# A change to a kernel

A Trainium2 kernel in raw Bass. Each change is traced through the code before it is run; then its result is given, and at the end why.

## The inputs

From the reference program:

~~~python
kernel_name = 'mk_conv_seq_d2_conv_nchw512_r4_27cdda'
~~~

The reference program's inputs, by name, type and shape:

~~~text
x: float32 [4, 128, 16, 16]
L0_conv_w_qkv: float32 [384, 128, 1, 1]
L0_conv_w_dw: float32 [384, 1, 5, 5]
L0_conv_w_pw: float32 [384, 8, 1, 1]
L0_conv_w_proj: float32 [128, 256, 1, 1]
L1_conv_W_theta: float32 [64, 128]
L1_conv_b_theta: float32 [64]
L1_conv_W_phi: float32 [64, 128]
L1_conv_b_phi: float32 [64]
L1_conv_W_fuse: float32 [128, 128]
L1_conv_b_fuse: float32 [128]
~~~

## The kernel

This version passes the check below. Parts that the changes do not touch are left out, as marked.

~~~python
from contextlib import ExitStack
import numpy as np
import concourse.bass as bass
from concourse import mybir
F32 = mybir.dt.float32
F32R = mybir.dt.float32r
ALU = mybir.AluOpType
ACT = mybir.ActivationFunctionType
AX_X = mybir.AxisListType.X
P = 128
B, C, H, W = 4, 128, 16, 16
N = H * W
E = 8
HEADS = 16
KINDS = 3
QUADS = 4
PHASES = 4
GROUPS = KINDS * QUADS
TAPS = 5
HP, WP = H // 2, W // 2
PIX = HP * WP
NPIX = B * PIX
SEGS = QUADS * B
PCOL = WP + 1
PROW = SEGS * PCOL
PIN = HP * PROW
PEND = (HP + 2) * PROW + 1
PLEN = 2 * PROW + (QUADS - 1) * B * PCOL + 2 + PIN
WIN = 3
WPIX = 2 * WIN
D = 64
EPS = 1e-15
Q, K, V = 0, 1, 2
ORDER = (K, Q, V)
TAP_LEN = GROUPS * TAPS * TAPS
TAP_PAD = TAPS + 1
TAP_VIEW = TAPS * TAPS + TAP_PAD
TAP_STEP = KINDS * TAPS * TAPS
# ... lines 39 to 46 stand in the diff
    py, px = p % 32 // E // 2, p // E % 2
    valid = []
# ... lines 49 to 60 stand in the diff
    with ExitStack() as ctx:
        def sb(name, *shape, dtype=F32):
            return ctx.enter_context(nc.sbuf_tensor(name, list(shape), dtype))
        def sem(name):
            return ctx.enter_context(nc.semaphore(name))
        xs = sb("xs", P, B, N)
        xp = sb("xp", P, 2, 4, P)
        wqkv_n = sb("wqkv_n", P, KINDS, C)
        wpw_n = sb("wpw_n", GROUPS * E, QUADS * E)
        wpw_r = sb("wpw_r", GROUPS * E, QUADS, PHASES, E)
        wproj_n = sb("wproj_n", P, 2 * P)
        wproj_p = sb("wproj_p", P, P)
# ... lines 73 to 92 stand in the diff
        wproj_t = sb("wproj_t", P, 2, P)
        wfuse_t = sb("wfuse_t", P, C)
        wtp_t = sb("wtp_t", P, 2 * D)
        wsel = sb("wsel", P, KINDS, QUADS, N_VALID)
        wconv = sb("wconv", P, KINDS, QUADS, WIN * WIN, 4 * E)
        toks = sb("toks", P, KINDS, 2, 4 * P)
        kt0 = sb("kt0", P, 2, 4, P)
# ... lines 100 to 106 stand in the diff
        vk = [sb(f"vk{a}", P, B, P) for a in range(2)]
        ks = [sb(f"ks{a}", P, B, 32) for a in range(2)]
        m2 = [sb(f"m2{a}", P, B, P) for a in range(2)]
# ... lines 110 to 121 stand in the diff
        rrs = sb("rrs", P, B, 2)
        pr = sb("pr", P, B, 2, N)
        pn = sb("pn", P, B, 2, N)
        pt = sb("pt", P, B, 2, N)
        ys = sb("ys", P, B, N)
        bank = ctx.enter_context(nc.psum_tensor("bank", [P, 8, 512], F32))
        ld_wqkv = [sem(f"ld_wqkv{k}") for k in range(KINDS)]
        ld_x = [sem(f"ld_x{n}") for n in range(2)]
        ld_valid, ld_const = sem("ld_valid"), sem("ld_const")
        ld_taps, ld_wpw, ld_wproj, ld_wl1, ld_bias = (sem("ld_taps"), sem("ld_wpw"), sem("ld_wproj"),
                                                     sem("ld_wl1"), sem("ld_bias"))
        stored = sem("stored")
        xp_act, xp_dve = [sem(f"xp_act{n}") for n in range(2)], [sem(f"xp_dve{n}") for n in range(2)]
# ... lines 135 to 142 stand in the diff
        wt_mm, wt_out = sem("wt_mm"), sem("wt_out")
        wl_mm, wproj_out, wl1_out = sem("wl_mm"), sem("wproj_out"), sem("wl1_out")
        tok_mm = [sem(f"tok_mm{k}") for k in range(KINDS)]
        tok_out = [[sem(f"tok_out{k}{pair}") for pair in range(2)] for k in range(KINDS)]
        kt0_out, vt0_out = sem("kt0_out"), sem("vt0_out")
        plane_mm = [sem(f"plane_mm{k}") for k in range(KINDS)]
        plane_act = [sem(f"plane_act{k}") for k in range(KINDS)]
        plane_dve = [sem(f"plane_dve{k}") for k in range(KINDS)]
# ... lines 151 to 154 left out
        natq_mm, rq1_act, rq1_dve = sem("natq_mm"), sem("rq1_act"), sem("rq1_dve")
        ks_sum = [sem(f"ks_sum{a}") for a in range(2)]
# ... lines 157 to 171 stand in the diff
        rrs_out, pn_out = sem("rrs_out"), sem("pn_out")
        pt_mm, pt_out = sem("pt_mm"), [sem(f"pt_out{b}") for b in range(B)]
        y_mm, y_out = sem("y_mm"), sem("y_out")
        WARM, WQKV_T, TAPS_PS, WPW_T = 3, 4, 5, 6
        TOK = {K: (0, 1), Q: (6, 7), V: (4, 5)}
# ... lines 177 to 193 stand in the diff
            return t[:, pair].rearrange("p a (m c) -> p a m c", c=E)
        def tokens_bank(kind, pair):
            return bank[:, TOK[kind][pair], :].rearrange("p (a m c) -> p a m c", a=PHASES, c=E)
        def plane_interior(kind, half):
            v = planes[:, kind, PROW:PROW + PIN].rearrange("p (y s x) -> p s y x", s=SEGS, x=PCOL)
            return v[:, 8 * half:8 * half + 8, :, 1:PCOL]
        def plane_bank(kind, half):
            return bank[:, PLANE[kind][half], :].rearrange("p (s y x) -> p s y x", y=HP, x=WP)
        def window(i, kind, quad, u, v):
            first = u * PROW + quad * B * PCOL + v
            t = planes[32 * i:32 * (i + 1), kind, first:first + PIN].rearrange("p (y s x) -> p s y x", s=SEGS, x=PCOL)
            return t[:, 0:B, :, 0:WP]
        def taps_bank(u, yy):
# ... lines 207 to 212 stand in the diff
            return sel[:, u, yy], mask.unsqueeze(1).broadcast_to([P, QUADS, WIN, 2])
        def conv_weights(kind):
            shape = [P, QUADS, N_VALID, E]
            o = wconv[:, kind].rearrange("p q n (w o) -> p q (n w) o", o=E)
            pw = wpw_t[:, :, :].rearrange("p (q k) o -> p k q o", k=KINDS)[:, kind]
            return (o, wsel[:, kind].unsqueeze(3).broadcast_to(shape), pw.unsqueeze(2).broadcast_to(shape))
        def conv_out(kind, half):
            return conv[:, kind, 2 * half:2 * half + 2, :], bank[:, 2 * half:2 * half + 2, 0:NPIX]
        def by_token_rows(t, pair):
            return t[:, pair].rearrange("p a (h e) -> p h a e", e=E)
        def by_token_bank(i):
            return bank[:, i, :].rearrange("p (h a e) -> p h a e", a=PHASES, e=E)
        def natq_bank(aa):
            return bank[:, NATQ[aa], :].rearrange("c (q b y x) -> c q b y x", q=2, b=B, x=WP)
        def m2_half(a, pair):
            i, at = M2[a][pair]
            return m2[a][:, 2 * pair:2 * pair + 2, :].rearrange("p b c -> p (b c)"), bank[:, i, at:at + 2 * P]
        def result_parts(b):
            return [slice(0, N)] if b < B - 1 else [slice(0, P), slice(P, N)]
        block = ctx.enter_context(nc.Block())
        @block.sync
        def _(sp):
            def load_wqkv(kind):
# ... lines 236 to 250 stand in the diff
            for b in range(B - 1):
                sp.wait_ge(y_out, b + 1)
                sp.dma_start(out[b].rearrange("c h w -> c (h w)"), ys[:, b, :]).then_inc(stored, 16)
            for half in range(2):
                sp.wait_ge(y_out, B + half)
                pixels = slice(P * half, P * (half + 1))
                sp.dma_start(out[B - 1].rearrange("c h w -> c (h w)")[:, pixels], ys[:, B - 1, pixels]).then_inc(stored, 16)
            sp.wait_ge(stored, 16 * (B + 1))
        @block.gpsimd
        def _(pool):
# ... lines 261 to 264 left out
            pool.dma_start(valid, const_in[:, 0:N_VALID]).then_inc(ld_valid, 16)
            pool.wait_ge(ld_wpw, 16)
# ... lines 267 to 274 stand in the diff
            nc.gpsimd.tensor_tensor(*conv_weights(Q), ALU.mult).then_inc(wconv_pool, 1)
            pool.wait_ge(ld_wproj, 16)
            nc.gpsimd.tensor_copy(wproj_p[:, :].rearrange("o (q i d) -> o q i d", q=QUADS, d=E),
# ... lines 278 to 285 stand in the diff
            for pair in range(2):
                pool.wait_ge(tok_out[K][pair], 1)
                nc.gpsimd.tensor_scalar_max(by_head(kt0, pair), tokens_of(K, pair), 0.0).then_inc(kt0_out, 1)
# ... lines 289 to 302 stand in the diff
                act.dma_start(xs[:, 2 * n:2 * n + 2, :],
                              x[2 * n:2 * n + 2].rearrange("b c h w -> c b (h w)")).then_inc(ld_x[n], 16)
            act.wait_ge(warm_set, 1)
            nc.scalar.activation(table[:, :], warm[:, 0:1], ACT.Exp).then_inc(table_set, 1)
# ... lines 307 to 315 stand in the diff
            for pair in range(2):
                act.wait_ge(ld_x[pair], 16)
                nc.scalar.activation(*pixel_rows(pair, 0), ACT.Copy).then_inc(xp_act[pair], 1)
# ... lines 319 to 338 stand in the diff
                nc.scalar.activation(by_token_rows(kt1, pair), by_token_bank(TR_K[pair]), ACT.Copy).then_inc(kt1_out, 1)
            act.wait_ge(natq_mm, 1)
            for bb in range(2):
                nc.scalar.activation(parity(rq[1], 1, 1 - bb), natq_bank(0)[:, bb], ACT.Relu).then_inc(rq1_act, 1)
            act.wait_ge(m2_mm[0], 1)
            nc.scalar.activation(m2[0][:, :, :].rearrange("p b c -> p (b c)"), bank[:, M2[0][0][0], :],
                                 ACT.Copy).then_inc(m2_act[0], 1)
            conv_first_rounds(V, 3)
            for pair in range(2):
                act.wait_ge(tr_v_mm, pair + 1)
# ... lines 349 to 362 stand in the diff
                                     ACT.Copy).then_inc(gf_out[b], 1)
            def exponentials(b):
                act.wait_ge(nmx_out, b + 1)
                for qc in range(2):
                    nc.scalar.activation(pr[:, b, qc, :], bank[:, FIRST[b], qc * N:(qc + 1) * N], ACT.Exp,
                                         bias=nmx[:, b, qc:qc + 1],
                                         accum_out=rs[:, b, qc:qc + 1]).then_inc(exp_out, 1)
            def transposed(b):
                act.wait_ge(pt_mm, b + 1)
                nc.scalar.activation(pt[:, b].rearrange("p k n -> p (k n)"), bank[:, SECOND[b], :], ACT.Copy).then_inc(pt_out[b], 1)
# ... lines 373 to 377 left out
        def _(dve):
            nc.vector.memset(warm[:, :], 0.0).then_inc(warm_set, 1)
            nc.vector.memset(tap_base[:, 0:TAP_PAD], 0.0).then_inc(base_zero, 1)
            nc.vector.memset(tap_base[:, TAP_PAD + TAP_LEN:TAP_ROW], 0.0).then_inc(base_zero, 1)
# ... lines 382 to 384 left out
            ones = tap_sel[:, SEL_PAD:SEL_PAD + P].rearrange("p (i a c) -> p a i c", a=PHASES, c=E)[:, 0]
            nc.vector.tensor_copy(ones, ident[0:QUADS * E, 0:QUADS * E].rearrange("p (i c) -> p i c", c=E)).then_inc(sel_set, 1)
            nc.vector.memset(planes[:, :, 0:PROW], 0.0).then_inc(border_zero, 1)
            nc.vector.memset(planes[:, :, PROW + PIN:PEND], 0.0).then_inc(border_zero, 1)
            cols = planes[:, :, PROW:PROW + PIN].rearrange("p k (m x) -> p k m x", x=PCOL)
            nc.vector.memset(cols[:, :, :, 0], 0.0).then_inc(border_zero, 1)
# ... lines 391 to 393 left out
            def plane(kind):
# ... lines 395 to 433 stand in the diff
                    nc.vector.tensor_scalar_max(*conv_out(kind, 1), 0.0).then_inc(conv_dve, 1)
                else:
                    nc.vector.tensor_copy(*conv_out(kind, 1)).then_inc(conv_dve, 1)
            def key_sums(a):
                dve.wait_ge(ld_const, 16)
# ... lines 439 to 469 stand in the diff
            nc.vector.tensor_reduce(ksum[0][:, :, :].rearrange("p q b -> p (q b)"), k_relu[:, :, :], AX_X,
                                    ALU.add).then_inc(ks_sum[0], 1)
            plane(V)
            dve.wait_ge(conv_act, 1)
            dve.wait_ge(conv_dve, 1)
# ... lines 475 to 481 stand in the diff
            key_sums(1)
            guard(0)
            reciprocals(0)
            dve.wait_ge(natq_mm, 2)
# ... lines 486 to 500 stand in the diff
                dve.wait_ge(proj_mm, b + 1)
                nc.vector.tensor_tensor(x1[:, b, :], bank[:, FIRST[b], 0:N], xs[:, b, :], ALU.add).then_inc(x1_out, 1)
            def maxima(b):
                dve.wait_ge(f_mm, b + 1)
                nc.vector.tensor_reduce(nmx[:, b, :], bank[:, FIRST[b], :].rearrange("p (q n) -> p q n", q=2),
                                        AX_X, ALU.max, negate=True).then_inc(nmx_out, 1)
            def values(b):
                dve.wait_ge(tp_out, 2 * b + 2)
                nc.vector.tensor_copy(gf[:, b].rearrange("p k c -> p (k c)"),
                                      bank[:, SECOND[b], N:2 * N]).then_inc(gf_out[b], 1)
            def normalize(b):
# ... lines 512 to 514 left out
                for qc in range(2):
                    nc.vector.tensor_scalar_mul(pn[:, b, qc, :], pr[:, b, qc, :], rrs[:, b, qc:qc + 1]).then_inc(pn_out, 1)
            def transposed(b):
                dve.wait_ge(pt_mm, b + 1)
                nc.vector.tensor_copy(pt[:, b].rearrange("p k n -> p (k n)"), bank[:, SECOND[b], :]).then_inc(pt_out[b], 1)
            def result(b):
                for n, pixels in enumerate(result_parts(b)):
                    dve.wait_ge(y_mm, b + 1 + n)
# ... lines 523 to 529 stand in the diff
                            (normalize, 2), (transposed, 1), (normalize, 3), (result, 0), (result, 1),
                            (result, 2), (result, 3)):
# ... lines 532 to 551 stand in the diff
                                            wqkv_t[:, kind, :], start=True, stop=True)
                last.then_inc(tok_mm[kind], 1)
            def to_planes(kind):
                for half in range(2):
                    for n in range(4):
                        quad, pair = 2 * half + n // 2, n % 2
                        pe.wait_ge(tok_out[kind][pair], 1)
                        src = toks[:, kind, pair, quad * P:(quad + 1) * P]
                        last = nc.tensor.transpose(bank[:, PLANE[kind][half], n * P:(n + 1) * P], src, ident[:, :])
                    last.then_inc(plane_mm[kind], 1)
            def convolve(kind, windows):
                for n in windows:
                    for quad in range(QUADS):
                        for i in range(QUADS):
                            w = wconv[32 * i:32 * (i + 1), kind, quad, n, :]
                            last = nc.tensor.matmul(bank[32 * quad:32 * (quad + 1), i, 0:NPIX],
                                                    w, window(i, kind, quad, n // WIN, n % WIN),
                                                    start=n == 0, stop=n == WIN * WIN - 1)
                if n == WIN * WIN - 1:
                    last.then_inc(conv_mm, 1)
            def plain_queries(pair):
                src = xs[:, 2 * pair:2 * pair + 2, :].rearrange("c b n -> c (b n)")
                nc.tensor.matmul(bank[:, Q0[pair], :], wqkv_t[:, Q, :], src, start=True, stop=True).then_inc(q0_mm, 1)
            def by_token(kind, pair, banks, done):
                for r in range(4):
                    src = conv[:, kind, r, pair * P:(pair + 1) * P]
                    last = nc.tensor.transpose(bank[:, banks[pair], r * P:(r + 1) * P], src, ident[:, :])
                last.then_inc(done, 1)
            def key_totals(a):
                pe.wait_ge(ks_sum[a], 1)
                for r in range(4):
                    last = nc.tensor.matmul(bank[32 * r:32 * (r + 1), TOTAL, B * a:B * (a + 1)], total, ksum[a][:, r, :],
                                            start=True, stop=True)
                last.then_inc(tot_mm, 1)
            def denominators(a):
                for b in range(B):
                    last = nc.tensor.matmul(bank[32 * b:32 * (b + 1), DEN, a * N:(a + 1) * N], ks[a][:, b, :], rq[a][:, b, :],
                                            start=True, stop=True)
                last.then_inc(den_mm[a], 1)
# ... lines 591 to 599 stand in the diff
                    i, at = M2[a][pair]
                    at += b % 2 * P
# ... lines 602 to 649 stand in the diff
            pe.wait_ge(tok_out[V][0], 1)
# ... lines 651 to 656 left out
            nc.tensor.transpose(bank[:, WL, 3 * P:3 * P + D], wth_n[:, :], ident[0:D, 0:D])
            nc.tensor.transpose(bank[:, WL, 3 * P + D:4 * P], wph_n[:, :], ident[0:D, 0:D]).then_inc(wl_mm, 1)
            pe.wait_ge(tok_out[V][1], 1)
# ... lines 660 to 663 left out
            pe.wait_ge(plane_act[Q], 1)
            pe.wait_ge(plane_dve[Q], 1)
# ... lines 666 to 672 left out
            pe.wait_ge(ld_const, 16)
# ... lines 674 to 676 left out
            pe.wait_ge(plane_act[V], 1)
            pe.wait_ge(plane_dve[V], 1)
# ... lines 679 to 685 left out
            pe.wait_ge(ks_out, 2)
            pe.wait_ge(kt1_out, 1)
            denominators(0)
            for aa in range(2):
                for bb in range(2):
                    w = gather[:, 32 * (2 * aa + bb):32 * (2 * aa + bb + 1)]
                    for r in range(4):
                        last = nc.tensor.matmul(bank[32 * r:32 * (r + 1), NATQ[aa], bb * NPIX:(bb + 1) * NPIX], w,
                                                conv[:, Q, r, :], start=True, stop=True)
                last.then_inc(natq_mm, 1)
            convolve(V, range(3, 6))
# ... lines 697 to 702 left out
            pe.wait_ge(rq1_act, 2)
# ... lines 704 to 735 stand in the diff
            project(0, 1)
            project(1, 1)
            pe.wait_ge(m2_dve, 1)
            project(2, 1)
            project(3, 1)
            def theta_phi_values(b):
                pe.wait_ge(x1_out, b + 1)
                nc.tensor.matmul(bank[:, SECOND[b], 0:N], wtp_t[:, :], x1[:, b, :], start=True, stop=True)
                for kc in range(2):
# ... lines 745 to 756 stand in the diff
                for kc in range(2):
                    for qc in range(2):
                        at = kc * N + qc * P
                        last = nc.tensor.transpose(bank[:, SECOND[b], at:at + P], pn[:, b, qc, kc * P:(kc + 1) * P], ident[:, :])
                last.then_inc(pt_mm, 1)
            def attend(b):
                pe.wait_ge(pt_out[b], 1)
                for n, pixels in enumerate(result_parts(b)):
                    dst = bank[:, (FIRST[b], SECOND[b])[n], pixels]
                    for kc in range(2):
# ... lines 767 to 773 stand in the diff
_INS = ["x", "L0_conv_w_qkv", "L0_conv_w_dw", "L0_conv_w_pw", "L0_conv_w_proj", "L1_conv_W_theta",
# ... lines 775 to 789 left out
~~~

## The check

Each version is built for the chip and then run in the instruction-level simulator with its race detector on. The run must end, and the outputs must be finite and agree with the reference within bounds. A version can fail by a data race, a semaphore race, a deadlock, NaN or inf, wrong values, a read of memory that it has not written, or a refusal by the build. The simulator fills memory that was never written with NaN and refuses most reads of bytes that still belong to an earlier tile.

## Change 1, to the kernel above

~~~diff
--- before.py
+++ after.py
@@ -39,8 +39,9 @@
 TAP_ROW = QUADS * TAP_STEP + KINDS * TAPS * TAPS
 SEL_PAD = (PHASES - 1) * E
 N_VALID = WPIX * WPIX
-WARM_UP = 7
-N_CONST = N_VALID + 3 * P + 32
+HALF = P // 2
+WARM_UP = 3
+N_CONST = N_VALID + HEADS + HALF + 2 * P + 32
 def shape_constants():
     p = np.arange(P)[:, None]
     m = np.arange(P)[None, :]
@@ -49,12 +50,13 @@
     for u, v, yy, xx in np.ndindex(WIN, WIN, 2, 2):
         dy, dx = 2 * u + yy - 1 + py, 2 * v + xx - 1 + px
         valid.append((dy >= 0) & (dy < TAPS) & (dx >= 0) & (dx < TAPS))
-    same = p // E == m // E
+    head = p // E == m[:, :HEADS]
+    same = p % HALF // E == m[:, :HALF] // E
     pick = (p % 2 == 0) & (p % 32 // 2 == m // E)
     gather = p == m % 32 // E * 32 + m // 32 * E + m % E
     s = m[:, :32]
     total = (p % E == s % E) & (p // 32 == s // E)
-    parts = [*valid, same, pick, gather, total]
+    parts = [*valid, head, same, pick, gather, total]
     return np.concatenate([np.asarray(a, np.float32) for a in parts], axis=1)
 def conv_attention_kernel(nc, x, w_qkv, w_dw, w_pw, w_proj, w_theta, b_theta, w_phi, b_phi,
                           w_fuse, b_fuse, const_in, out):
@@ -73,20 +75,24 @@
         wfuse_n = sb("wfuse_n", P, C)
         wth_n = sb("wth_n", D, C)
         wph_n = sb("wph_n", D, C)
-        bth = sb("bth", D, 1)
-        bph = sb("bph", D, 1)
+        bth = sb("bth", P, 1)
+        bph = sb("bph", P, 1)
         bfu = sb("bfu", P, 1)
-        bth_s = sb("bth_s", D, 1)
+        bth_s = sb("bth_s", P, 1)
         ident = sb("ident", P, P)
         consts = sb("consts", P, N_CONST)
         at = N_VALID
         valid = consts[:, 0:at]
-        same, pick, gather = (consts[:, at + n * P:at + (n + 1) * P] for n in range(3))
-        total = consts[:, at + 3 * P:at + 3 * P + 32]
-        pick_b = sb("pick_b", P, B, P, dtype=F32R)
+        head = consts[:, at:at + HEADS]
+        at += HEADS
+        same = consts[:, at:at + HALF]
+        at += HALF
+        pick, gather = (consts[:, at + n * P:at + (n + 1) * P] for n in range(2))
+        total = consts[:, at + 2 * P:at + 2 * P + 32]
         warm = sb("warm", P, N)
         table = sb("table", P, 1)
         tap_base = sb("tap_base", QUADS * E, TAP_ROW)
+        tap_all = sb("tap_all", P, TAP_LEN + TAP_PAD)
         tap_sel = sb("tap_sel", QUADS * E, P + 2 * SEL_PAD)
         wqkv_t = sb("wqkv_t", P, KINDS, P)
         wpw_t = sb("wpw_t", P, GROUPS, E)
@@ -100,7 +106,8 @@
         vt0 = sb("vt0", P, 2, 4, P)
         planes = sb("planes", P, KINDS, PLEN)
         k_relu = sb("k_relu", P, SEGS, PIX)
-        rq = [sb(f"rq{a}", P, B, N) for a in range(2)]
+        rq_all = sb("rq", P, B, 2, N)
+        rq = [rq_all[:, :, a, :] for a in range(2)]
         conv = sb("conv", P, KINDS, 4, NPIX)
         kt1 = sb("kt1", P, 2, 4, P)
         vt1 = sb("vt1", P, 2, 4, P)
@@ -110,12 +117,10 @@
         ksum = [sb(f"ksum{a}", P, 4, B) for a in range(2)]
         den = [sb(f"den{a}", P, N) for a in range(2)]
         rden = [sb(f"rden{a}", P, N) for a in range(2)]
-        rden_hi = [sb(f"rden_hi{a}", P, N, dtype=F32R) for a in range(2)]
-        rden_lo = [sb(f"rden_lo{a}", P, N, dtype=F32R) for a in range(2)]
-        qs = [sb(f"qs{a}", P, B, N) for a in range(2)]
+        qs = sb("qs", P, B, 2, N)
         x1 = sb("x1", P, B, N)
-        theta = sb("theta", D, B, N)
-        phi = sb("phi", D, B, N)
+        theta = sb("theta", P, 2, N)
+        phi = sb("phi", P, 2, N)
         gf = sb("gf", P, B, 2, C)
         nmx = sb("nmx", P, B, 2)
         rs = sb("rs", P, B, 2)
@@ -135,8 +140,8 @@
         wpw_spread, wproj_set = sem("wpw_spread"), sem("wproj_set")
         border_zero, warm_set, ident_set = sem("border_zero"), sem("warm_set"), sem("ident_set")
         base_zero, sel_zero, sel_set = sem("base_zero"), sem("sel_zero"), sem("sel_set")
-        pick_zero, pick_set, table_set = sem("pick_zero"), sem("pick_set"), sem("table_set")
-        taps_mm = [sem(f"taps_mm{k}") for k in range(KINDS)]
+        table_set = sem("table_set")
+        taps_mm, taps_copied = sem("taps_mm"), sem("taps_copied")
         wsel_out = [sem(f"wsel_out{k}") for k in range(KINDS)]
         wpw_mm, wpw_out = sem("wpw_mm"), sem("wpw_out")
         wconv_pool, wconv_dve = sem("wconv_pool"), sem("wconv_dve")
@@ -157,15 +162,13 @@
         tot_mm = sem("tot_mm")
         ks_out = sem("ks_out")
         vk_mm = [sem(f"vk_mm{a}") for a in range(2)]
-        vk_out = [sem(f"vk_out{a}") for a in range(2)]
+        vk_out, vk_zero = [sem(f"vk_out{a}") for a in range(2)], sem("vk_zero")
         den_mm = [sem(f"den_mm{a}") for a in range(2)]
         den_out = [sem(f"den_out{a}") for a in range(2)]
         rden_out = [sem(f"rden_out{a}") for a in range(2)]
-        rden_split = [sem(f"rden_split{a}") for a in range(2)]
         m2_mm = [sem(f"m2_mm{a}") for a in range(2)]
         m2_act, m2_dve = [sem(f"m2_act{a}") for a in range(2)], sem("m2_dve")
-        bc_mm = [sem(f"bc_mm{a}") for a in range(2)]
-        qs_out = [sem(f"qs_out{a}") for a in range(2)]
+        bc_mm, qs_out = sem("bc_mm"), sem("qs_out")
         proj_mm, x1_out = sem("proj_mm"), sem("x1_out")
         tf_mm, tp_out, gf_out = sem("tf_mm"), sem("tp_out"), [sem(f"gf_out{b}") for b in range(B)]
         bias_scaled, f_mm, nmx_out, exp_out = sem("bias_scaled"), sem("f_mm"), sem("nmx_out"), sem("exp_out")
@@ -177,17 +180,17 @@
         PLANE = {K: (2, 3), Q: (6, 7), V: (6, 7)}
         WL, Q0 = 4, (5, 4)
         TOTAL, TR_K, NATQ = 5, (6, 7), (4, 5)
-        VK = ((5, 7), (0, 1))
+        VK = ((5, 7), (2, 3))
         DEN = 6
-        SPREAD = ((5, 7), (4, 6))
-        M2 = (((4, 0), (4, 2 * P)), ((4, 0), (6, 0)))
+        SPREAD = (4, 5, 6, 7)
+        M2 = (((4, 0), (4, 2 * P)), ((0, 0), (1, 0)))
         TR_V = (0, 1)
-        FIRST, SECOND = (2, 3, 5, 7), (0, 1, 4, 6)
+        FIRST, SECOND = (4, 5, 6, 7), (2, 3, 0, 1)
         def pixel_rows(pair, py):
             v = xs[:, 2 * pair:2 * pair + 2].rearrange("c b (y p x q) -> c p q (b y) x", p=2, q=2, y=HP, x=WP)
             return xp[:, pair, 2 * py:2 * py + 2, :].rearrange("c q (m x) -> c q m x", x=WP), v[:, py]
         def parity(t, py, px):
-            return t[:, :, :].rearrange("c b (y p x q) -> c p q b y x", p=2, q=2, y=HP, x=WP)[:, py, px]
+            return t.rearrange("c b (y p x q) -> c p q b y x", p=2, q=2, y=HP, x=WP)[:, py, px]
         def tokens_of(kind, pair):
             return toks[:, kind, pair, :].rearrange("p (m a c) -> p a m c", a=PHASES, c=E)
         def by_head(t, pair):
@@ -207,6 +210,11 @@
             at = TAPS * (2 * u + yy)
             rows = bank[:, TAPS_PS, 0:QUADS * TAP_VIEW].rearrange("p (q t) -> p q t", t=TAP_VIEW)
             return rows[:, :, at:at + WPIX].rearrange("p q (v b) -> p q v b", b=2)
+        def taps_row(kind, u, yy):
+            at = TAPS * TAPS * kind + TAPS * (2 * u + yy)
+            steps = [tap_all[:, at + TAP_STEP * q:at + TAP_STEP * q + WPIX] for q in range(QUADS)]
+            first = steps[0]
+            return bass.AP(first.tensor, first.offset, [first.ap[0], [TAP_STEP, QUADS], [2, WIN], [1, 2]])
         def taps_kept(kind, u, yy):
             sel = wsel[:, kind].rearrange("p q (u v a b) -> p u a q v b", u=WIN, v=WIN, a=2)
             mask = valid.rearrange("p (u v a b) -> p u a v b", u=WIN, v=WIN, a=2)[:, u, yy]
@@ -236,15 +244,23 @@
                 src = w_qkv.rearrange("(h k c) i u v -> k h c (i u v)", k=KINDS, c=E)[kind]
                 sp.dma_start(wqkv_n[:, kind, :], src).then_inc(ld_wqkv[kind], 16)
             load_wqkv(K)
-            sp.dma_start(wpw_n[:, :].rearrange("p (i c) -> p i c", c=E),
-                         w_pw.rearrange("(i p) c u v -> p i (c u v)", i=QUADS)).then_inc(ld_wpw, 16)
             for i in range(QUADS):
                 src = w_dw.rearrange("(i g c) o u v -> i c g (o u v)", i=QUADS, c=E)[i]
                 dst = tap_base[E * i:E * (i + 1), TAP_PAD:TAP_PAD + TAP_LEN].rearrange("c (g t) -> c g t", t=TAPS * TAPS)
                 sp.dma_start(dst, src).then_inc(ld_taps, 16)
+            sp.dma_start(wpw_n[:, :].rearrange("p (i c) -> p i c", c=E),
+                         w_pw.rearrange("(i p) c u v -> p i (c u v)", i=QUADS)).then_inc(ld_wpw, 16)
             load_wqkv(Q)
             load_wqkv(V)
             sp.dma_start(wproj_n[:, :], w_proj.rearrange("o c u v -> o (c u v)")).then_inc(ld_wproj, 16)
+            sp.wait_ge(base_zero, 2)
+            sp.wait_ge(ld_taps, 16 * QUADS)
+            for a in range(PHASES):
+                shift = TAPS * (a // 2) + a % 2
+                for i in range(QUADS):
+                    src = tap_base[E * i:E * (i + 1), shift:shift + TAP_LEN + TAP_PAD]
+                    dst = tap_all[32 * i + E * a:32 * i + E * (a + 1), :]
+                    sp.dma_start(dst, src).then_inc(taps_copied, 16)
             sp.dma_start(wfuse_n[:, :], w_fuse).then_inc(ld_wl1, 16)
             sp.dma_start(wth_n[:, :], w_theta).then_inc(ld_wl1, 16)
             sp.dma_start(wph_n[:, :], w_phi).then_inc(ld_wl1, 16)
@@ -267,8 +283,10 @@
             nc.gpsimd.tensor_copy(wpw_r[:, :, :, :], wpw_n[:, :].rearrange("p (i c) -> p i c", c=E).unsqueeze(2).broadcast_to(
                 [GROUPS * E, QUADS, PHASES, E])).then_inc(wpw_spread, 1)
             pool.dma_start(consts[:, N_VALID:N_CONST], const_in[:, N_VALID:N_CONST]).then_inc(ld_const, 16)
-            pool.dma_start(bth[:, :], b_theta.rearrange("(p o) -> p o", o=1)).then_inc(ld_bias, 16)
-            pool.dma_start(bph[:, :], b_phi.rearrange("(p o) -> p o", o=1)).then_inc(ld_bias, 16)
+            for n in range(2):
+                rows = slice(D * n, D * (n + 1))
+                pool.dma_start(bth[rows, :], b_theta.rearrange("(p o) -> p o", o=1)).then_inc(ld_bias, 16)
+                pool.dma_start(bph[rows, :], b_phi.rearrange("(p o) -> p o", o=1)).then_inc(ld_bias, 16)
             pool.dma_start(bfu[:, :], b_fuse.rearrange("(p o) -> p o", o=1)).then_inc(ld_bias, 16)
             pool.wait_ge(wpw_out, 1)
             pool.wait_ge(wsel_out[Q], 1)
@@ -278,8 +296,7 @@
                                   wproj_n[:, 0:P].rearrange("o (i q d) -> o q i d", i=QUADS, d=E)).then_inc(wproj_set, 1)
             pool.wait_ge(wsel_out[V], 1)
             nc.gpsimd.tensor_tensor(*conv_weights(V), ALU.mult).then_inc(wconv_pool, 1)
-            pool.wait_ge(plane_act[K], 1)
-            pool.wait_ge(plane_dve[K], 1)
+            pool.wait_ge(plane_act[K], 2)
             inner = planes[:, K, PROW:PROW + PIN].rearrange("p (y s x) -> p s y x", s=SEGS, x=PCOL)[:, :, :, 1:PCOL]
             nc.gpsimd.tensor_scalar_max(k_relu[:, :, :].rearrange("p s (y x) -> p s y x", x=WP), inner,
                                         0.0).then_inc(k_relu_out, 1)
@@ -289,14 +306,6 @@
             for pair in range(2):
                 pool.wait_ge(tok_out[V][pair], 1)
                 nc.gpsimd.tensor_copy(by_head(vt0, pair), tokens_of(V, pair)).then_inc(vt0_out, 1)
-            nc.gpsimd.memset(pick_b[:, :, :].bitcast(F32), 0.0).then_inc(pick_zero, 1)
-            pool.wait_ge(ld_const, 16)
-            pool.wait_ge(pick_zero, 1)
-            for b in range(B):
-                rows = slice(32 * b, 32 * (b + 1))
-                if b:
-                    pool.wait_ge(pick_set, b)
-                nc.gpsimd.tensor_copy(pick_b[rows, b], pick[rows]).then_inc(pick_set, 1)
         @block.scalar
         def _(act):
             for n in range(2):
@@ -307,9 +316,9 @@
             def tokens(kind, pair):
                 act.wait_ge(tok_mm[kind], pair + 1)
                 nc.scalar.activation(tokens_of(kind, pair), tokens_bank(kind, pair), ACT.Copy).then_inc(tok_out[kind][pair], 1)
-            def plane(kind):
-                act.wait_ge(plane_mm[kind], 1)
-                nc.scalar.activation(plane_interior(kind, 0), plane_bank(kind, 0), ACT.Copy).then_inc(plane_act[kind], 1)
+            def plane(kind, half):
+                act.wait_ge(plane_mm[kind], half + 1)
+                nc.scalar.activation(plane_interior(kind, half), plane_bank(kind, half), ACT.Copy).then_inc(plane_act[kind], 1)
             def conv_first_rounds(kind, n):
                 act.wait_ge(conv_mm, n)
                 nc.scalar.activation(*conv_out(kind, 0), ACT.Relu if kind == K else ACT.Copy).then_inc(conv_act, 1)
@@ -319,20 +328,21 @@
             tokens(K, 0)
             tokens(K, 1)
             act.wait_ge(border_zero, 3)
-            plane(K)
+            plane(K, 0)
+            plane(K, 1)
             tokens(Q, 0)
             tokens(V, 0)
             conv_first_rounds(K, 1)
-            plane(Q)
+            plane(Q, 0)
             act.wait_ge(wl_mm, 1)
             nc.scalar.activation(wproj_t[:, :, :].rearrange("p a c -> p (a c)"), bank[:, WL, 0:2 * P],
                                  ACT.Copy).then_inc(wproj_out, 1)
             nc.scalar.activation(wfuse_t[:, :], bank[:, WL, 2 * P:2 * P + C], ACT.Copy).then_inc(wl1_out, 1)
             nc.scalar.activation(wtp_t[:, :], bank[:, WL, 3 * P:3 * P + 2 * D], ACT.Copy).then_inc(wl1_out, 1)
             act.wait_ge(q0_mm, 1)
-            nc.scalar.activation(rq[0][:, 0:2, :].rearrange("p b n -> p (b n)"), bank[:, Q0[0], :],
+            nc.scalar.activation(rq[0][:, 0:2, :], bank[:, Q0[0], :].rearrange("p (b n) -> p b n", b=2),
                                  ACT.Relu).then_inc(rq0_act, 1)
-            plane(V)
+            plane(V, 0)
             conv_first_rounds(Q, 2)
             for pair in range(2):
                 act.wait_ge(tr_k_mm, pair + 1)
@@ -349,14 +359,16 @@
                 nc.scalar.activation(by_token_rows(vt1, pair), by_token_bank(TR_V[pair]), ACT.Copy).then_inc(vt1_out, 1)
             act.wait_ge(m2_mm[1], 1)
             nc.scalar.activation(*m2_half(1, 0), ACT.Copy).then_inc(m2_act[1], 1)
-            act.wait_ge(ld_bias, 48)
+            act.wait_ge(ld_bias, 80)
             act.wait_ge(bias_scaled, 1)
             def theta_phi(b):
                 act.wait_ge(tf_mm, b + 1)
                 src = bank[:, SECOND[b], :]
-                nc.scalar.activation(theta[:, b, :], src[0:D, 0:N], ACT.Identity, bias=bth_s[:, 0:1],
+                rows = slice(D * (b % 2), D * (b % 2 + 1))
+                nc.scalar.activation(theta[rows, b // 2, :], src[0:D, 0:N], ACT.Identity, bias=bth_s[rows, 0:1],
                                      scale=D ** -0.5).then_inc(tp_out, 1)
-                nc.scalar.activation(phi[:, b, :], src[D:2 * D, 0:N], ACT.Identity, bias=bph[:, 0:1]).then_inc(tp_out, 1)
+                nc.scalar.activation(phi[rows, b // 2, :], src[D:2 * D, 0:N], ACT.Identity,
+                                     bias=bph[rows, 0:1]).then_inc(tp_out, 1)
             def values(b):
                 act.wait_ge(tf_mm, b + 1)
                 nc.scalar.activation(gf[:, b].rearrange("p k c -> p (k c)"), bank[:, SECOND[b], N:2 * N],
@@ -395,39 +407,48 @@
                 dve.wait_ge(plane_mm[kind], 2)
                 nc.vector.tensor_copy(plane_interior(kind, 1), plane_bank(kind, 1)).then_inc(plane_dve[kind], 1)
             def kept_taps(kind):
-                dve.wait_ge(taps_mm[kind], 1)
-                dve.wait_ge(ld_valid, 16)
+                if kind == K:
+                    dve.wait_ge(taps_mm, 1)
+                    dve.wait_ge(ld_valid, 16)
+                else:
+                    dve.wait_ge(taps_copied, 16 * PHASES * QUADS)
                 for u in range(WIN):
                     for yy in range(2):
                         sel, mask = taps_kept(kind, u, yy)
-                        last = nc.vector.tensor_tensor(sel, taps_bank(u, yy), mask, ALU.mult)
+                        src = taps_bank(u, yy) if kind == K else taps_row(kind, u, yy)
+                        last = nc.vector.tensor_tensor(sel, src, mask, ALU.mult)
                 last.then_inc(wsel_out[kind], 1)
             def regroup(t):
                 return t.rearrange("c k (i q e) -> c k q i e", i=QUADS, e=E)
             def ungroup(t):
                 return t.rearrange("c k (q i e) -> c k q i e", i=QUADS, e=E)
+            def pixels(pair):
+                dve.wait_ge(ld_x[pair], 16)
+                nc.vector.tensor_copy(*pixel_rows(pair, 1)).then_inc(xp_dve[pair], 1)
+            pixels(0)
             dve.wait_ge(wt_mm, 1)
             nc.vector.tensor_copy(ungroup(wqkv_t[:, K:K + 1, :])[:, 0],
                                   regroup(bank[:, WQKV_T:WQKV_T + 1, 0:P])[:, 0]).then_inc(wt_out, 1)
-            for pair in range(2):
-                dve.wait_ge(ld_x[pair], 16)
-                nc.vector.tensor_copy(*pixel_rows(pair, 1)).then_inc(xp_dve[pair], 1)
+            pixels(1)
             kept_taps(K)
             dve.wait_ge(wpw_mm, 1)
             nc.vector.tensor_copy(wpw_t[:, :, :].rearrange("p g o -> p (g o)"), bank[:, WPW_T, 0:GROUPS * E]).then_inc(wpw_out, 1)
             dve.wait_ge(wsel_out[K], 1)
             dve.wait_ge(wpw_out, 1)
             nc.vector.tensor_tensor(*conv_weights(K), ALU.mult).then_inc(wconv_dve, 1)
-            dve.wait_ge(border_zero, 3)
-            plane(K)
             dve.wait_ge(wt_mm, 3)
             for n, kind in ((1, Q), (2, V)):
                 nc.vector.tensor_copy(ungroup(wqkv_t[:, kind:kind + 1, :])[:, 0],
                                       regroup(bank[:, WQKV_T:WQKV_T + 1, n * P:(n + 1) * P])[:, 0]).then_inc(wt_out, 1)
             kept_taps(Q)
+            dve.wait_ge(border_zero, 3)
             tokens(Q, 1)
             kept_taps(V)
             tokens(V, 1)
+            for a in range(2):
+                for c in range(2):
+                    other = vk[a][HALF * c:HALF * (c + 1), :, HALF * (1 - c):HALF * (2 - c)]
+                    nc.vector.memset(other, 0.0).then_inc(vk_zero, 1)
             def conv_last_rounds(kind, n):
                 dve.wait_ge(conv_mm, n)
                 if kind == K:
@@ -439,31 +460,27 @@
                 dve.wait_ge(tot_mm, 2)
                 shape = [P, B, HEADS, 2]
                 sums = bank[:, TOTAL, B * a:B * (a + 1)]
-                mask = same.rearrange("p (h e) -> p h e", e=E)[:, :, 0:2]
+                mask = head.unsqueeze(1).unsqueeze(3)
                 dst = ks[a][:, :, :].rearrange("p b (h t) -> p b h t", t=2)
                 nc.vector.tensor_tensor(dst, sums.unsqueeze(2).unsqueeze(3).broadcast_to(shape),
-                                        mask.unsqueeze(1).broadcast_to(shape), ALU.mult).then_inc(ks_out, 1)
-            def attend_sums(a, n):
+                                        mask.broadcast_to(shape), ALU.mult).then_inc(ks_out, 1)
+            def attend_sums(a, n, c):
                 dve.wait_ge(vk_mm[a], 2)
-                src = bank[:, VK[a][n], 0:2 * P].rearrange("p (r m) -> p r m", m=P)
-                dst = vk[a][:, :, :].rearrange("p (r n) m -> p n r m", n=2)[:, n]
-                nc.vector.tensor_tensor(dst, src, same.unsqueeze(1).broadcast_to([P, 2, P]), ALU.mult).then_inc(vk_out[a], 1)
+                half = slice(HALF * c, HALF * (c + 1))
+                src = bank[half, VK[a][n], 0:P].rearrange("p (r m) -> p r m", m=HALF)
+                dst = vk[a][half, :, half].rearrange("p (r n) m -> p n r m", n=2)[:, n]
+                mask = same[half].unsqueeze(1).broadcast_to([HALF, 2, HALF])
+                nc.vector.tensor_tensor(dst, src, mask, ALU.mult).then_inc(vk_out[a], 1)
             def guard(a):
                 dve.wait_ge(den_mm[a], 1)
                 nc.vector.tensor_scalar_add(den[a][:, :], bank[:, DEN, a * N:(a + 1) * N], EPS).then_inc(den_out[a], 1)
             def reciprocals(a):
                 dve.wait_ge(den_out[a], 1)
                 nc.vector.reciprocal(rden[a][:, :], den[a][:, :]).then_inc(rden_out[a], 1)
-                dve.wait_ge(rden_out[a], 1)
-                nc.vector.tensor_copy(rden_hi[a][:, :], rden[a][:, :]).then_inc(rden_split[a], 1)
-                dve.wait_ge(rden_split[a], 1)
-                nc.vector.tensor_tensor(rden_lo[a][:, :], rden[a][:, :], rden_hi[a][:, :].bitcast(F32),
-                                        ALU.subtract).then_inc(rden_split[a], 1)
-            def scale_q(a, pair):
-                dve.wait_ge(bc_mm[a], pair + 1)
-                o = qs[a][:, 2 * pair:2 * pair + 2, :].rearrange("p b n -> p (b n)")
-                q = rq[a][:, 2 * pair:2 * pair + 2, :].rearrange("p b n -> p (b n)")
-                nc.vector.tensor_tensor(o, bank[:, SPREAD[a][pair], :], q, ALU.mult).then_inc(qs_out[a], 1)
+            def scale_q(b):
+                dve.wait_ge(bc_mm, 1)
+                nc.vector.tensor_tensor(qs[:, b].rearrange("p a n -> p (a n)"), bank[:, SPREAD[b], :],
+                                        rq_all[:, b].rearrange("p a n -> p (a n)"), ALU.mult).then_inc(qs_out, 1)
             conv_last_rounds(K, 1)
             plane(Q)
             dve.wait_ge(k_relu_out, 1)
@@ -475,7 +492,7 @@
             nc.vector.tensor_reduce(ksum[1][:, :, :], conv[:, K].rearrange("p r (b n) -> p r b n", b=B), AX_X,
                                     ALU.add).then_inc(ks_sum[1], 1)
             dve.wait_ge(q0_mm, 2)
-            nc.vector.tensor_scalar_max(rq[0][:, 2:4, :].rearrange("p b n -> p (b n)"), bank[:, Q0[1], :],
+            nc.vector.tensor_scalar_max(rq[0][:, 2:4, :], bank[:, Q0[1], :].rearrange("p (b n) -> p b n", b=2),
                                         0.0).then_inc(rq0_dve, 1)
             conv_last_rounds(Q, 2)
             key_sums(0)
@@ -486,15 +503,16 @@
             for bb in range(2):
                 nc.vector.tensor_scalar_max(parity(rq[1], 0, 1 - bb), natq_bank(1)[:, bb], 0.0).then_inc(rq1_dve, 1)
             for n in range(2):
-                attend_sums(0, n)
+                for c in range(2):
+                    attend_sums(0, n, c)
             guard(1)
             reciprocals(1)
             conv_last_rounds(V, 3)
-            for a in range(2):
-                for pair in range(2):
-                    scale_q(a, pair)
+            for b in range(B):
+                scale_q(b)
             for n in range(2):
-                attend_sums(1, n)
+                for c in range(2):
+                    attend_sums(1, n, c)
             dve.wait_ge(m2_mm[1], 2)
             nc.vector.tensor_copy(*m2_half(1, 1)).then_inc(m2_dve, 1)
             def first_layer(b):
@@ -523,7 +541,7 @@
                     src = bank[:, (FIRST[b], SECOND[b])[n], pixels]
                     nc.vector.scalar_tensor_tensor(ys[:, b, pixels], src, bfu[:, 0:1], x1[:, b, pixels],
                                                    ALU.add, ALU.add).then_inc(y_out, 1)
-            dve.wait_ge(ld_bias, 48)
+            dve.wait_ge(ld_bias, 80)
             nc.vector.tensor_scalar_mul(bth_s[:, :], bth[:, :], D ** -0.5).then_inc(bias_scaled, 1)
             for step, b in ((first_layer, 0), (first_layer, 1), (first_layer, 2), (first_layer, 3), (maxima, 0),
                             (maxima, 1), (normalize, 0), (maxima, 2), (values, 1), (normalize, 1), (maxima, 3),
@@ -532,20 +550,22 @@
                 step(b)
         @block.tensor
         def _(pe):
+            def keep_warm(n):
+                for _ in range(n):
+                    nc.tensor.matmul(bank[:, WARM, 0:N], warm[:, 0:P], warm[:, :], start=True, stop=True)
             pe.wait_ge(warm_set, 1)
-            for _ in range(WARM_UP):
-                nc.tensor.matmul(bank[:, WARM, 0:N], warm[:, 0:P], warm[:, :], start=True, stop=True)
+            keep_warm(WARM_UP)
             def weights(n):
                 kind = ORDER[n]
                 pe.wait_ge(ld_wqkv[kind], 16)
                 nc.tensor.transpose(bank[:, WQKV_T, n * P:(n + 1) * P], wqkv_n[:, kind, :], ident[:, :]).then_inc(wt_mm, 1)
-            def taps(kind):
+            def key_taps():
                 for a in range(PHASES):
-                    first = TAPS * TAPS * kind + TAPS * (a // 2) + a % 2
+                    first = TAPS * TAPS * K + TAPS * (a // 2) + a % 2
                     src = tap_base[:, first:first + QUADS * TAP_STEP].rearrange("p (q t) -> p q t", t=TAP_STEP)[:, :, 0:TAP_VIEW]
                     sel = tap_sel[:, SEL_PAD - E * a:SEL_PAD - E * a + P]
                     last = nc.tensor.matmul(bank[:, TAPS_PS, 0:QUADS * TAP_VIEW], sel, src, start=a == 0, stop=a == PHASES - 1)
-                last.then_inc(taps_mm[kind], 1)
+                last.then_inc(taps_mm, 1)
             def by_pixel(kind, pair):
                 for a in range(PHASES):
                     last = nc.tensor.matmul(bank[:, TOK[kind][pair], a * P:(a + 1) * P], xp[:, pair, a, :],
@@ -591,9 +611,11 @@
             def value_keys(a, vt, kt, pair):
                 for ph in range(PHASES):
                     for n in range(2):
-                        rows = slice(D * n, D * (n + 1))
-                        last = nc.tensor.matmul(bank[:, VK[a][n], pair * P:(pair + 1) * P], vt[rows, pair, ph, :],
-                                                kt[rows, pair, ph, :], start=ph == 0, stop=ph == PHASES - 1)
+                        for c in range(2):
+                            rows, cols = slice(D * n, D * (n + 1)), slice(HALF * c, HALF * (c + 1))
+                            last = nc.tensor.matmul(bank[cols, VK[a][n], pair * HALF:(pair + 1) * HALF],
+                                                    vt[rows, pair, ph, cols], kt[rows, pair, ph, cols],
+                                                    start=ph == 0, stop=ph == PHASES - 1)
                 last.then_inc(vk_mm[a], 1)
             def projected_sums(a, pair):
                 for b in (2 * pair, 2 * pair + 1):
@@ -602,48 +624,43 @@
                     last = nc.tensor.matmul(bank[:, i, at:at + P], vk[a][:, b, :], wproj_t[:, a, :], start=True, stop=True)
                 if a or pair:
                     last.then_inc(m2_mm[a], 1)
-            def spread(a):
-                pe.wait_ge(rden_split[a], 2)
-                for b in range(B):
-                    dst = bank[:, SPREAD[a][b // 2], b % 2 * N:(b % 2 + 1) * N]
-                    nc.tensor.matmul(dst, pick_b[:, b, :], rden_hi[a][:, :], start=True, stop=False)
-                    last = nc.tensor.matmul(dst, pick_b[:, b, :], rden_lo[a][:, :], start=False, stop=True)
-                    if b % 2:
-                        last.then_inc(bc_mm[a], 1)
+            def spread():
+                for a in range(2):
+                    pe.wait_ge(rden_out[a], 1)
+                    for b in range(B):
+                        rows = slice(32 * b, 32 * (b + 1))
+                        last = nc.tensor.matmul(bank[:, SPREAD[b], a * N:(a + 1) * N], pick[rows], rden[a][rows, :],
+                                                start=True, stop=True)
+                last.then_inc(bc_mm, 1)
             pe.wait_ge(ident_set, 2)
             weights(0)
+            keep_warm(1)
             pe.wait_ge(wt_out, 1)
             pe.wait_ge(xp_act[0], 1)
             pe.wait_ge(xp_dve[0], 1)
             by_pixel(K, 0)
+            pe.wait_ge(xp_act[1], 1)
+            pe.wait_ge(xp_dve[1], 1)
+            by_pixel(K, 1)
             pe.wait_ge(sel_set, 1)
             pe.wait_ge(base_zero, 2)
             pe.wait_ge(ld_taps, 16 * QUADS)
-            taps(K)
-            pe.wait_ge(xp_act[1], 1)
-            pe.wait_ge(xp_dve[1], 1)
-            by_pixel(K, 1)
+            key_taps()
             pe.wait_ge(wpw_spread, 1)
             nc.tensor.transpose(bank[:, WPW_T, 0:GROUPS * E], wpw_r[:, :, :, :].rearrange("p i a c -> p (i a c)"),
                                 ident[0:GROUPS * E, 0:GROUPS * E]).then_inc(wpw_mm, 1)
+            to_planes(K)
             weights(1)
             weights(2)
-            to_planes(K)
-            pe.wait_ge(wsel_out[K], 1)
-            taps(Q)
             pe.wait_ge(wconv_dve, 1)
-            pe.wait_ge(plane_act[K], 1)
-            pe.wait_ge(plane_dve[K], 1)
+            pe.wait_ge(plane_act[K], 2)
             convolve(K, range(0, 3))
             pe.wait_ge(wpw_out, 1)
             pe.wait_ge(wt_out, KINDS)
             by_pixel(Q, 0)
             by_pixel(Q, 1)
-            pe.wait_ge(wsel_out[Q], 1)
-            taps(V)
             convolve(K, range(3, 6))
             by_pixel(V, 0)
-            pe.wait_ge(wsel_out[V], 1)
             by_pixel(V, 1)
             convolve(K, range(6, 9))
             to_planes(Q)
@@ -704,32 +721,32 @@
             pe.wait_ge(den_out[0], 1)
             denominators(1)
             convolve(V, range(6, 8))
-            pe.wait_ge(vk_out[0], 2)
+            pe.wait_ge(vk_zero, 4)
+            pe.wait_ge(vk_out[0], 4)
             projected_sums(0, 0)
             projected_sums(0, 1)
-            pe.wait_ge(pick_set, B)
-            spread(0)
             convolve(V, range(8, 9))
             pe.wait_ge(m2_act[0], 1)
-            pe.wait_ge(den_out[1], 1)
-            spread(1)
+            spread()
             pe.wait_ge(conv_act, 3)
             pe.wait_ge(conv_dve, 3)
             by_token(V, 0, TR_V, tr_v_mm)
             by_token(V, 1, TR_V, tr_v_mm)
             def project(b, a):
-                last = nc.tensor.matmul(bank[:, FIRST[b], 0:N], m2[a][:, b, :], qs[a][:, b, :],
+                last = nc.tensor.matmul(bank[:, FIRST[b], 0:N], m2[a][:, b, :], qs[:, b, a, :],
                                         start=a == 0, stop=a == 1)
                 if a == 1:
                     last.then_inc(proj_mm, 1)
-            pe.wait_ge(qs_out[0], 2)
-            for b in range(B):
+            for b in range(2):
+                pe.wait_ge(qs_out, b + 1)
                 project(b, 0)
             pe.wait_ge(vt1_out, 2)
             value_keys(1, vt1, kt1, 0)
             value_keys(1, vt1, kt1, 1)
-            pe.wait_ge(vk_out[1], 2)
-            pe.wait_ge(qs_out[1], 2)
+            for b in range(2, B):
+                pe.wait_ge(qs_out, b + 1)
+                project(b, 0)
+            pe.wait_ge(vk_out[1], 4)
             projected_sums(1, 0)
             projected_sums(1, 1)
             pe.wait_ge(m2_act[1], 1)
@@ -745,12 +762,16 @@
                     last = nc.tensor.matmul(bank[:, SECOND[b], N + kc * C:N + (kc + 1) * C], x1[:, b, kc * P:(kc + 1) * P],
                                             wfuse_t[:, :], start=True, stop=True)
                 last.then_inc(tf_mm, 1)
-            def scores(b):
-                pe.wait_ge(tp_out, 2 * b + 2)
+            def scores(pair):
+                pe.wait_ge(tp_out, 4 * pair + 4)
                 for qc in range(2):
-                    last = nc.tensor.matmul(bank[:, FIRST[b], qc * N:(qc + 1) * N], theta[:, b, qc * P:(qc + 1) * P],
-                                            phi[:, b, :], start=True, stop=True)
-                last.then_inc(f_mm, 1)
+                    for n in range(2):
+                        rows = slice(D * n, D * (n + 1))
+                        last = nc.tensor.matmul(bank[:, FIRST[2 * pair + n], qc * N:(qc + 1) * N],
+                                                theta[rows, pair, qc * P:(qc + 1) * P], phi[rows, pair, :],
+                                                start=True, stop=True)
+                        if qc == 1:
+                            last.then_inc(f_mm, 1)
             def transpose_probs(b):
                 pe.wait_ge(pn_out, 2 * b + 2)
                 pe.wait_ge(gf_out[b], 1)
@@ -767,7 +788,7 @@
                         last = nc.tensor.matmul(dst, gf[:, b, kc, :], pt[:, b, kc, pixels], start=kc == 0, stop=kc == 1)
                     last.then_inc(y_mm, 1)
             for step, b in ((theta_phi_values, 0), (theta_phi_values, 1), (theta_phi_values, 2), (scores, 0),
-                            (scores, 1), (theta_phi_values, 3), (scores, 2), (scores, 3), (transpose_probs, 0),
+                            (theta_phi_values, 3), (scores, 1), (transpose_probs, 0),
                             (transpose_probs, 1), (attend, 0), (transpose_probs, 2), (attend, 1),
                             (transpose_probs, 3), (attend, 2), (attend, 3)):
                 step(b)
~~~

### Trace

1. Hunks in order.
 - Constants: `head` [128,16] and `same` [128,64] replace a 128-wide `same`.
 - Buffers: `bth`, `bph`, `bth_s` grow to 128 rows. `tap_all` is new, `pick_b` and `rden_hi/lo` go, `rq_all` and `qs` are interleaved by a, and `theta`/`phi` are packed in pairs.
 - Semaphores: `taps_mm` becomes single; `taps_copied` and `vk_zero` are new; `bc_mm` and `qs_out` become single.
 - Banks: VK[1], SPREAD, M2[1], FIRST and SECOND move.
 - SP: 16 SBUF copies are added. Pool: bias loads go from 3 to 5, and the pick code goes.
 - ACT: both halves of plane K, and `theta_phi` by row half. DVE: taps from `tap_all`, `pixels` moved, `attend_sums` by half, `scale_q(b)`.
 - PE: `key_taps`, `keep_warm`, 64x64 `value_keys`, fp32 `spread`, paired `scores`.

2. Constants. N_CONST = 36+16+64+256+32 = 404, and the parts concatenate 36, 16, 64, 128, 128, 32 in the same order as the slices. `head[p,h]` is p//8==h, which is what the old `same[..., 0:2]` gave per head. The sizes agree.

3. `tap_all`: bounds and values. TAP_LEN=300, TAP_PAD=6, TAP_ROW=375. The source is `tap_base[..., shift:shift+306]` with shift 0, 1, 5, 6, so it ends at 312 at most. Columns 306.. come from the second memset, 0..5 from the first and the middle from the loads. SP waits `base_zero, 2` and `ld_taps, 64`. The destinations 32i+8a cover all 128 partitions.
 The reader's last element is 25·2+25+75·3+6 = 306, inside the row. The old path put tap_base[8i+c, 25k+shift+75q+5(2u+yy)+j] on partition 32i+8a+c, and the new address gives the same element.
 The hand-built pattern has steps [75,4],[2,3],[1,2] after the partition dim; all stay in the row, as the Trainium skill asks of later dims (SBUF page). The DVE wait is 16·4·4=256, the full total of 16 copies, so no partial count can meet it.

4. Is bank 5 (TAPS_PS) still protected after `pe.wait_ge(wsel_out[K], 1)` went? PE waits `wconv_dve, 1`, and DVE waits `wsel_out[K]` before that multiply. `by_pixel(V)`, which reuses banks 4 and 5, follows it and also `wt_out, KINDS`. Bank 6 (WPW_T) is covered by `wpw_out, 1`.

5. Startup order. DVE does pixels(0), K weight copy (wt_mm 1), pixels(1), taps, wpw. PE does weights(0), by_pixel(K,0), by_pixel(K,1), key_taps, the wpw transpose, to_planes, weights(1), weights(2), then waits `wconv_dve`. to_planes needs only ACT's tokens, and `wconv_dve` needs nothing that PE issues later. DVE's `wt_mm, 3` follows the multiply and needs only the weights transposes, which PE issues before its `wconv_dve` wait. No cycle. `keep_warm(1)` writes bank 3 before any reader exists; to_planes overwrites it later from the same queue.

6. Plane K. ACT increments `plane_act[K]` twice; pool and PE wait for 2. ACT waits `border_zero, 3` first. Convolve K overwrites banks 2 and 3 only after both reads. DVE's own border wait still precedes plane(Q).

7. `vk` halves. value_keys writes `bank[cols, VK[a][n], pair*64...]`: n=0 (row tile 0) and n=1 (row tile 64) use different banks, and c=0/1 use different quadrants. The PSUM page's collision between row tiles in one bank is therefore avoided, and the interleaved start flags act on separate bank×quadrant regions. Pair 1's start clears bits, not pair 0's finished data.
 attend_sums reads columns 0:128 as r,m and writes diagonal halves with b=2r+n; mask p%64//8==m//8 is the old one on these blocks. The off-diagonal halves are memset, four in all, and PE waits `vk_zero, 4`. `vk_out` reaches 4 per a, and PE waits 4. Every byte of vk is written before projected_sums.

8. spread(). Row tile 32b goes to bank 4+b, so no two row tiles share a bank. Readers of the earlier contents: bank 4's M2[0] by `m2_act[0]`, NATQ[0] by `rq1_act, 2`; bank 5 and 7's VK[0] by `vk_out[0], 4`, whose DVE instructions stand after NATQ[1]'s reads; bank 6's DEN by `rden_out[1]`, which follows den_out. `pick` is loaded before PE's `ld_const, 16`. Operands are plain fp32, both starting at partition 32b, so the hi/lo split is not needed.
 Could `bc_mm` at its single increment leave an earlier bank unfinished? The Trainium skill (TensorE page) states that matmuls complete in program order, row tiles included, so it covers all eight.

9. scale_q reads `rq_all[:, b]` for both a. ACT's parts are ordered by PE's waits before bc_mm. Any rq1_dve wait would lie in left-out lines; denominators(1), which reads rq[1], already relies on it. The flat views are contiguous, 512 elements each. DVE reaches scale_q after conv_last_rounds(V), whose convolve precedes spread on PE. No cycle.

10. project. project(b,0) waits `qs_out, b+1`, then overwrites bank 4+b after its own scale_q read; the other scale_q reads are in other banks. value_keys(1) writes banks 2 and 3 after `conv_dve, 3`. attend_sums(1) on DVE comes after scale_q(3), which needs only bc_mm. projected_sums(1) writes banks 0 and 1 after `vt1_out, 2`. ACT then reads bank 0 and DVE bank 1. No other start=True enters bank 4+b between project(b,0) and project(b,1), so the accumulation holds.

11. Second layer. SECOND banks 2,3 were read under `vk_out[1]`, bank 0 under `m2_act[1]`, bank 1 under `m2_dve`; all are waited first. For odd b the theta activation in `theta_phi` reads partitions 0:64 and writes 64:128 with bias at 64. Input and output starts need not match: the old phi went 64 to 0 with its bias at 0. `bth` and `bph` fill both halves; five loads give 80, as waited.

12. scores(pair). It waits tp_out 4, then 8. Row tiles 0 and 64 write different banks. f_mm rises in b order, each after its bank's second column half. FIRST banks were read by first_layer, covered by x1_out 3 before scores(0) and 4 before scores(1).
 Can pairing create a cycle? DVE's maxima 0 and 1, then normalize 0, need only scores(0); maxima 2 needs theta_phi(3). An ACT order with exponentials(0) before theta_phi(1), or exponentials(2) before theta_phi(3), would lock. ACT's step list is in the left-out lines and is not altered, so this stays an unseen risk rather than a finding.

13. Removed names. pick_set, rden_split, the per-kind taps_mm and their waits go together in every printed block. SBUF use falls: 2 KiB pick_b, 4 KiB hi/lo and 4 KiB theta/phi against about 1.2 KiB for tap_all.

14. No fault follows from the printed lines. The riskiest new access is spread's reuse of banks 4–7, closed by `m2_act[0]`, `vk_out[0], 4` and `rden_out[1]`. The residual doubt is the unseen ACT order against paired scores. The forecast is a pass.

Verdict before the run: it passes the check (chance of passing: 82 in 100).

### Result

The version failed with a data race.

~~~text
PsumBankConflict: PSUM bank conflict (core 0): PE WRITE(bank) and the earlier DVE READ(bank) both use PSUM bank 6, partitions 0-31, and nothing orders them: the earlier instruction is DVE instruction #57 and engine PE is only synchronized with DVE instructions through #56.
Prior Instruction I-312 : DVE TensorScalarPtr wait:S[den_mm1]>=1 out=[dt.float32@den1_set:[[256, 128], [1, 256]]] in=[dt.float32@bank_set+3328:[[4096, 128], [1, 256]], 0.000000000000001] op0=AluOpType.add reverse0=False op1=AluOpType.bypass reverse1=False apply_transpose=False is_tensor_scalar_addr=False is_scalar_tensor_tensor=False is_tensor_tensor_scan=False negate_second_output=False  update:S[den_out1]++1
Current Instruction I-1042 :  PE Matmult out=[dt.float32@bank_set+3072:[[4096, 128], [1, 256]]] in=[dt.float32@rden0_set+16384:[[256, 32], [1, 256]], dt.float32@consts_set+25972:[[404, 32], [1, 128]]] start_tensor_calc=True stop_tensor_calc=True tile_size=(32, 128) tile_position=(64, 0) 
~~~

## Trying a fix

The PE write at `bank` 3072 is bank 6, columns 0 to 255, from row tile 64 and `rden0`: `spread()` at a=0, b=2. The earlier DVE read at 3328 is bank 6, columns 256 to 511: `guard(1)`, which raises `den_out1`. Different columns of one bank still conflict. The new `spread()` waits only for `rden_out[0]` before its a=0 matmuls; `rden_out[1]` is awaited after all four of them. Step 8 credited that late wait with protecting bank 6. The change dropped `pe.wait_ge(den_out[1], 1)`, which stood ahead of the old write to bank 6. A repair can put `guard(1)` before the first write there. That wait before `spread()` suffices. Banks 4, 5 and 7 are already covered by `rq1_act`, `m2_act[0]` and `vk_out[0]`.

~~~diff
--- before.py
+++ after.py
@@ -728,4 +728,5 @@
             convolve(V, range(8, 9))
             pe.wait_ge(m2_act[0], 1)
+            pe.wait_ge(den_out[1], 1)
             spread()
             pe.wait_ge(conv_act, 3)
~~~

`den_out[1]` rises when `guard(1)` has finished its read, so every write of `spread()` follows it. No cycle arises: `guard(1)` needs `denominators(1)` and `attend_sums(0)`, whose matmuls PE issues earlier, and `conv_last_rounds(V, 3)` stands after it on DVE. The count is one, as in the old code. The remaining risk is a second fault hidden behind this one, chiefly the unseen ACT order against the paired `scores`. Chance of passing: 85 in 100.

The patched version passed the check.

The pass confirms that the wait before `spread()` orders `guard(1)` ahead of the write to bank 6; the patched version was not run on a chip. It cures the fault and keeps the whole rewrite. It orders slightly more than the fault needs: the a=0 matmuls into banks 4 and 5, which come before the one into bank 6, now wait for `guard(1)` too. The same wait inside `spread()`, ahead of b=2 on the first trip, is another place; it was not run.

## Why change 1 failed

The rule comes from the code and the PSUM page: a DVE read and a PE write of one bank in the same 32-partition quadrant must be ordered, whatever columns they touch; here the patch puts the read by `guard(1)` first. Before the change, `spread(0)` used banks 5 and 7; `spread(1)` wrote bank 6 after its waits.

A run on a chip could go wrong too, if the accesses overlap: the Trainium skill's PSUM page gives `PSUM_COLLISION`, status 1004 and mostly wrong data for the reader. How often they would overlap was not run.

The trace in hindsight. Step 8 went wrong: "bank 6's DEN by `rden_out[1]`, which follows den_out". The chain from `guard(1)` to `rden_out[1]` is true; what went unchecked is where PE meets it. Running the loop's first trip up to b=2 would have shown it.

Step 13 holds for the removed names it lists, but it looks no further: a wait was dropped while its semaphore `den_out` survives, and no step of the trace, step 1 included, lists that wait. Step 14 repeats the error by naming this reuse as closed. In step 3 the figure 306 is the end of the slice; the last index is 305, which is inside the row of 306 elements.

The ACT order left open in step 12 was no finding, and the patched version passed.

To carry over. When two calls merge into one loop whose wait is taken per trip, check each PSUM bank that a trip writes against the waits met by then. A wait on a later trip protects nothing earlier.
